# Same-engine ordering and double-buffering in the hand-synchronised sandwich kernel: the `pair` buffer, plus self-waits on the Vector and Scalar engines

A Trainium2 kernel in raw Bass, reviewed for correctness before it was run.

## The reference

~~~python
import numpy as np
import jax
import jax.numpy as jnp
def _softmax(x, axis=-1):
    return jax.nn.softmax(x, axis=axis)
def _gelu(x):
    return jax.nn.gelu(x, approximate=True)
def _silu(x):
    return jax.nn.silu(x)
def _sigmoid(x):
    return jax.nn.sigmoid(x)
def _layernorm(x, axis=-1, eps=1e-05):
    m = jnp.mean(x, axis=axis, keepdims=True)
    v = jnp.var(x, axis=axis, keepdims=True)
    return (x - m) / jnp.sqrt(v + eps)
def _scatter_add(tgt, idx, src, axis=0):
    return tgt.at[idx].add(src)
def _segment_sum(src, seg, n):
    return jax.ops.segment_sum(src, seg, n)
kernel_name = 'mk_sandwich_d1_jaxref_r4_e4b3e1'
def setup_inputs(seed: int=0):
    np.random.seed(seed)
    _w = jnp.asarray
    def _L0_attn_setup():
        import jax, jax.numpy as jnp
        import numpy as np
        LN_EPS = 1e-05
        U_T = 1.0
        key = jax.random.key(seed)
        B, L, D, H = (2, 512, 256, 16)
        dk = D // H
        ks = jax.random.split(key, 4)
        x = jax.random.normal(ks[0], (B, L, D), jnp.float32)
        W_qkv = jax.random.normal(ks[1], (3 * D, D), jnp.float32) / np.sqrt(D)
        W_o = jax.random.normal(ks[2], (D, D), jnp.float32) / np.sqrt(D)
        W_LTM = jax.random.normal(ks[3], (H, dk, dk), jnp.float32) * 0.5
        return {'x': x, 'W_qkv': W_qkv, 'W_o': W_o, 'W_LTM': W_LTM, 'V_gs': jnp.zeros((H,), jnp.float32), 'V_T0': jnp.zeros((H,), jnp.float32), 'beta_tau': jnp.ones((H,), jnp.float32), 'beta_gm': jnp.ones((H,), jnp.float32) * 0.1, 'C_ch': jnp.ones((H,), jnp.float32), 'gamma': jnp.ones((H,), jnp.float32) * 0.1, 'alpha_ppd': jnp.ones((1,), jnp.float32), 'IC_threshold': jnp.ones((1,), jnp.float32)}
    _L0_attn_in = _L0_attn_setup()
    def _L0_ffn_setup():
        import jax, jax.numpy as jnp
        import numpy as np
        import math
        BETA = 0.9
        THRESHOLD = 1.0
        NUM_STEPS = 5
        ALPHA = 2.0
        @jax.custom_vjp
        def spike_fn(u):
            return (u > 0).astype(u.dtype)
        def _spike_fwd(u):
            return (spike_fn(u), u)
        def _spike_bwd(u, g):
            s = jnp.pi / 2.0 * ALPHA * u
            return (g * (ALPHA / 2.0) / (1.0 + s * s),)
        spike_fn.defvjp(_spike_fwd, _spike_bwd)
        key = jax.random.key(seed)
        k1, k2, k3 = jax.random.split(key, 3)
        n_embd = 256
        x = jax.random.normal(k1, (4, 512, n_embd), dtype=jnp.float32)
        W_fc = jax.random.normal(k2, (4 * n_embd, n_embd), dtype=jnp.float32) / math.sqrt(n_embd)
        W_proj = jax.random.normal(k3, (n_embd, 4 * n_embd), dtype=jnp.float32) / math.sqrt(4 * n_embd)
        return {'x': x, 'W_fc': W_fc, 'W_proj': W_proj}
    _L0_ffn_in = _L0_ffn_setup()
    _d = {'L0_attn_x': _L0_attn_in['x'], 'L0_attn_W_qkv': _L0_attn_in['W_qkv'], 'L0_attn_W_o': _L0_attn_in['W_o'], 'L0_attn_W_LTM': _L0_attn_in['W_LTM'], 'L0_attn_V_gs': _L0_attn_in['V_gs'], 'L0_attn_V_T0': _L0_attn_in['V_T0'], 'L0_attn_beta_tau': _L0_attn_in['beta_tau'], 'L0_attn_beta_gm': _L0_attn_in['beta_gm'], 'L0_attn_C_ch': _L0_attn_in['C_ch'], 'L0_attn_gamma': _L0_attn_in['gamma'], 'L0_attn_alpha_ppd': _L0_attn_in['alpha_ppd'], 'L0_attn_IC_threshold': _L0_attn_in['IC_threshold'], 'L0_ffn_W_fc': _L0_ffn_in['W_fc'], 'L0_ffn_W_proj': _L0_ffn_in['W_proj']}
    _x0 = _d['L0_attn_x']
    _d['L0_attn_x'] = jax.random.normal(jax.random.fold_in(jax.random.key(seed), 1), (8, 512, 256), dtype=_x0.dtype)
    del _x0
    return _d
def reference(L0_attn_x, L0_attn_W_qkv, L0_attn_W_o, L0_attn_W_LTM, L0_attn_V_gs, L0_attn_V_T0, L0_attn_beta_tau, L0_attn_beta_gm, L0_attn_C_ch, L0_attn_gamma, L0_attn_alpha_ppd, L0_attn_IC_threshold, L0_ffn_W_fc, L0_ffn_W_proj):
    def _L0_attn_ref(x, W_qkv, W_o, W_LTM, V_gs, V_T0, beta_tau, beta_gm, C_ch, gamma, alpha_ppd, IC_threshold):
        import jax, jax.numpy as jnp
        import numpy as np
        LN_EPS = 1e-05
        U_T = 1.0
        B, L, D = x.shape
        H, dk, _ = W_LTM.shape
        qkv = (x @ W_qkv.T).reshape(B, L, 3, H, dk)
        q, k, v = (qkv[:, :, 0], qkv[:, :, 1], qkv[:, :, 2])
        mu = k.mean(-1, keepdims=True)
        var = ((k - mu) ** 2).mean(-1, keepdims=True)
        k = (k - mu) / jnp.sqrt(var + LN_EPS)
        V_norm = (V_gs[:, None, None] - V_T0[:, None, None] + W_LTM) / U_T
        sp = jax.nn.softplus(V_norm)
        g_ch = beta_tau[:, None, None] * sp
        retention = jnp.exp(-g_ch / C_ch[:, None, None])
        G = beta_gm[:, None, None] * sp * jax.nn.sigmoid(V_norm)
        sign_mask = jnp.tanh(alpha_ppd * (g_ch - IC_threshold))
        coef = gamma[:, None, None] * sign_mask * G
        qL = jnp.moveaxis(q, 1, 0)
        kL = jnp.moveaxis(k, 1, 0)
        vL = jnp.moveaxis(v, 1, 0)
        def step(F, qkv_t):
            q_t, k_t, v_t = qkv_t
            hebbian = jnp.einsum('bhd,bhe->bhde', v_t, k_t)
            F = retention * F + coef * hebbian
            y_t = jnp.einsum('bhde,bhe->bhd', W_LTM + F, q_t)
            return (F, y_t)
        F0 = jnp.zeros((B, H, dk, dk), x.dtype)
        _, yL = jax.lax.scan(step, F0, (qL, kL, vL))
        y = jnp.moveaxis(yL, 0, 1).reshape(B, L, D)
        return y @ W_o.T
    def _L0_ffn_ref(x, W_fc, W_proj):
        import jax, jax.numpy as jnp
        import numpy as np
        import math
        BETA = 0.9
        THRESHOLD = 1.0
        NUM_STEPS = 5
        ALPHA = 2.0
        @jax.custom_vjp
        def spike_fn(u):
            return (u > 0).astype(u.dtype)
        def _spike_fwd(u):
            return (spike_fn(u), u)
        def _spike_bwd(u, g):
            s = jnp.pi / 2.0 * ALPHA * u
            return (g * (ALPHA / 2.0) / (1.0 + s * s),)
        spike_fn.defvjp(_spike_fwd, _spike_bwd)
        h = jnp.square(jax.nn.relu(jnp.einsum('bsd,fd->bsf', x, W_fc)))
        y = jnp.einsum('bsf,df->bsd', h, W_proj)
        def step(mem, _):
            reset = jax.lax.stop_gradient(spike_fn(mem - THRESHOLD))
            mem_new = BETA * mem + y - reset * THRESHOLD
            spk = spike_fn(mem_new - THRESHOLD)
            return (mem_new, spk)
        mem0 = jnp.zeros_like(y)
        _, spks = jax.lax.scan(step, mem0, None, length=NUM_STEPS)
        return jnp.sum(spks, axis=0) / NUM_STEPS
    x = L0_attn_x
    x = x + _layernorm(_L0_attn_ref(_layernorm(x, axis=-1), L0_attn_W_qkv, L0_attn_W_o, L0_attn_W_LTM, L0_attn_V_gs, L0_attn_V_T0, L0_attn_beta_tau, L0_attn_beta_gm, L0_attn_C_ch, L0_attn_gamma, L0_attn_alpha_ppd, L0_attn_IC_threshold), axis=-1)
    x = x + _layernorm(_L0_ffn_ref(_layernorm(x, axis=-1), L0_ffn_W_fc, L0_ffn_W_proj), axis=-1)
    return x
_drawn_inputs = setup_inputs
def setup_inputs(seed=0):
    import zlib
    import numpy as np
    out = dict(_drawn_inputs(seed))
    spreads = {'L0_attn_V_gs': (0.0, 2.0),
     'L0_attn_V_T0': (0.0, 2.0),
     'L0_attn_beta_tau': (1.0, 0.6),
     'L0_attn_beta_gm': (0.10000000149011612, 0.6),
     'L0_attn_C_ch': (1.0, 0.6),
     'L0_attn_gamma': (0.10000000149011612, 0.6)}
    factors = {}
    for name, (base, spread) in spreads.items():
        noise = np.random.default_rng([zlib.crc32(name.encode()), seed]).standard_normal(out[name].shape)
        drawn = base * np.exp(spread * noise) if base else spread * noise
        out[name] = jnp.asarray(drawn.astype(out[name].dtype))
    for name, factor in factors.items():
        out[name] = (out[name] * factor).astype(out[name].dtype)
    return out
~~~

## The kernel before

This version failed with a data race:

~~~text
RaceCondition: Single-core race (core 0)
WRITE(pair) without proper synchronization with prior op READ(pair) which is DVE instruction #87, but this WRITE is only synchronized with DVE instructions through #86.
Prior Instruction I-2098 : DVE TensorScalarPtr wait:S[pair_done]>=1 out=[dt.float32@state_set+1:[[1542, 128], [1, 256]]] in=[dt.float32@ret2_set:[[32, 128], [0, 256]], 0, dt.float32@pair_set:[[512, 128], [1, 256]]] op0=AluOpType.mult reverse0=False op1=AluOpType.add reverse1=False apply_transpose=False is_tensor_scalar_addr=False is_scalar_tensor_tensor=True is_tensor_tensor_scan=True negate_second_output=False 
Current Instruction I-2102 : DVE TensorScalarPtr wait:S[hebb_done]>=2 out=[dt.float32@pair_set:[[512, 128], [1, 256]]] in=[dt.float32@hebb_set+1024:[[2048, 128], [1, 256]], dt.float32@ret_set+8:[[32, 128], [1, 1]], dt.float32@hebb_set+1280:[[2048, 128], [1, 256]]] op0=AluOpType.mult reverse0=False op1=AluOpType.add reverse1=False apply_transpose=False is_tensor_scalar_addr=False is_scalar_tensor_tensor=True is_tensor_tensor_scan=False negate_second_output=False  update:S[pair_done]++1
~~~

~~~python
from contextlib import ExitStack
import numpy as np
import concourse.bass as bass
from concourse import mybir
F32 = mybir.dt.float32
ALU = mybir.AluOpType
ACT = mybir.ActivationFunctionType
AX = mybir.AxisListType
B, L, D, H, DK, F = 8, 512, 256, 16, 16, 1024
P = 128
KT = D // P
HALVES = KT
HH = H // HALVES
C = L // 2
TILES = L // P
FT = F // P
GRP = 4
SLOTS = 16
HS = SLOTS // HALVES
NS = 3
NZ = 8
LN_EPS = 1e-5
STEPS, BETA, THRESHOLD = 5, 0.9, 1.0
def spike_count(y):
    mem, spikes = np.float32(0), 0
    for _ in range(STEPS):
        reset = np.float32(mem - np.float32(THRESHOLD) > 0)
        mem = np.float32(np.float32(BETA) * mem + y) - reset * np.float32(THRESHOLD)
        spikes += int(mem - np.float32(THRESHOLD) > 0)
    return spikes
def spike_drives():
    out = []
    for k in range(1, STEPS + 1):
        low, high = np.float32(0), np.float32(2)
        while np.nextafter(low, high, dtype=np.float32) < high:
            mid = np.float32((low + high) / 2)
            low, high = (mid, high) if spike_count(mid) < k else (low, mid)
        out.append(float(low))
    return out
DRIVES = spike_drives()
def step_features(s):
    j = s % HS
    first = j // 2 + 8 * (j % 2)
    return s // HS, (first, first + 4)
def build(nc, x, w_qkv, w_o, w_fc, w_proj, w_ltm, head_params, shared_params, ident, head_mask, pick, out):
    ctx = ExitStack()
    with ctx:
        def sb(name, shape, dt=F32):
            return ctx.enter_context(nc.sbuf_tensor(name, shape, dt))
        def ps(name, shape):
            return ctx.enter_context(nc.psum_tensor(name, shape, F32))
        def sem(name):
            return ctx.enter_context(nc.semaphore(name))
        wqkv_sb = sb("wqkv_sb", [P, KT, 3 * D])
        wo_sb = sb("wo_sb", [P, HALVES, D])
        wfc_sb = sb("wfc_sb", [P, KT, F])
        wproj_sb = sb("wproj_sb", [P, FT, D])
        pick_sb = sb("pick_sb", [P, DK, P])
        ident_sb = sb("ident_sb", [P, P])
        mask_sb = sb("mask_sb", [P, HH])
        mean_sb = sb("mean_sb", [P, HH])
        wt = sb("wt", [P, HALVES * DK])
        hp = sb("hp", [P, 6, HALVES])
        shp = sb("shp", [P, 2])
        vn = sb("vn", [P, HALVES * DK])
        absv, zt, goc, marg, signm, sp_v, t0, t1, t2 = (
            sb(name, [P, HALVES * DK]) for name in "absv zt goc marg signm sp_v t0 t1 t2".split())
        gvt = sb("gvt", [P, HALVES])
        rch = sb("rch", [P, HALVES])
        ret = sb("ret", [P, HALVES * DK])
        ret2 = sb("ret2", [P, HALVES * DK])
        coef = sb("coef", [P, HALVES * DK])
        coefr = sb("coefr", [P, HALVES * DK])
        wblk = sb("wblk", [P, HALVES, DK, HH])
        cblk = sb("cblk", [P, HALVES, DK, HH])
        summer = sb("summer", [P, 2, HALVES, 4, GRP, 4 * HH])
        eps_sb = sb("eps_sb", [P, 2])
        ksum = sb("ksum", [P, KT, H])
        stats = [sb(f"stats{i}", [P, TILES, 6]) for i in range(4)]
        moments = [sb(f"moments{i}", [P, 3, TILES]) for i in range(4)]
        dev = [sb(f"dev{i}", [P, TILES]) for i in range(4)]
        rdev = [sb(f"rdev{i}", [P, TILES]) for i in range(4)]
        nmr = [sb(f"nmr{i}", [P, TILES]) for i in range(4)]
        xa = sb("xa", [P, TILES, D])
        xr = sb("xr", [P, TILES, D])
        xn = sb("xn", [P, TILES, D])
        xt = sb("xt", [P, KT, L])
        kc = sb("kc", [P, L])
        ksq = sb("ksq", [P, L])
        kdev = sb("kdev", [P, TILES * HH])
        krd = sb("krd", [P, TILES * HH])
        krx = sb("krx", [P, TILES * HH, DK])
        kf = sb("kf", [P, HALVES, L])
        qf = sb("qf", [P, HALVES, L])
        vf = sb("vf", [P, HALVES, L])
        qk = sb("qk", [P, HALVES, C])
        dv = sb("dv", [P, HALVES, C])
        hebb = sb("hebb", [P, 2, 2, L])
        pair = sb("pair", [P, 2, C])
        state = sb("state", [P, NS, 2, C + 1])
        prod = sb("prod", [P, NZ, 2, L])
        yt = sb("yt", [P, HALVES, L])
        oo = sb("oo", [P, TILES, D])
        on = sb("on", [P, TILES, D])
        x1 = sb("x1", [P, TILES, D])
        x1k = sb("x1k", [P, TILES, D])
        x1n = sb("x1n", [P, TILES, D])
        x1t = sb("x1t", [P, KT, L])
        hr = sb("hr", [P, 2, L])
        ht = sb("ht", [P, FT, L])
        yf = sb("yf", [P, TILES, D])
        spk = sb("spk", [P, TILES, D])
        sn = sb("sn", [P, TILES, D])
        res = sb("res", [P, TILES, D])
        p_rep = [ps(f"p_rep{i}", [P, 2, L]) for i in range(2)]
        p_y = [ps(f"p_y{i}", [P, L]) for i in range(HALVES)]
        p_a = ps("p_a", [P, L])
        p_c = ps("p_c", [P, L])
        S = {name: sem(name) for name in """
            x_in params_in tables_in weights_in again_in out_done keep_done
            setup_ready setup_exp centred tables_done setup_step
            n1_stats n1_diff n1_var n1_dev n1_step n1_done  xt_turned xt_done
            k_proj k_sq k_var k_dev k_rdev k_spread k_scale k_done  v_proj v_done  q_proj q_done
            qk_done own_sum dv_done
            rep_done hebb_done pair_done state_done prod_done sum_done y_copied y_done
            o_proj o_done n2_stats n2_diff n2_var n2_dev n2_step n2_done x1_done
            n3_stats n3_diff n3_var n3_dev n3_step n3_done  x1_turned x1t_done
            up_done relu_done h_done down_done yf_done
            spike_step n4_stats n4_diff n4_var n4_dev n4_step n4_done res_done""".split()}
        def wait(eng, name, value):
            if not isinstance(value, int) or value > 0:
                eng.wait_ge(S[name], value)
        def run(eng, iteration):
            iteration(0, True, False, False, True)
            iteration(1, True, True, False, True)
            with eng.Fori(2, B - 1) as g:
                iteration(g, True, True, True, True)
            iteration(B - 1, True, True, True, False)
            iteration(B, False, True, True, False)
            iteration(B + 1, False, False, True, False)
        def cols(u):
            at = (u % 2) * C + (u // 2) * P
            return slice(at, at + P)
        def x_tiles(a, b):
            return a[bass.ds(b * L, L), :].rearrange("(c p i) d -> p c i d", c=2, i=2)
        def tiles(t):
            return t[:, :, :].rearrange("p (c i) d -> p c i d", c=2)
        block = ctx.enter_context(nc.Block())
        @block.sync
        def _(sp):
            sp.dma_start(tiles(xa), x_tiles(x, 0)).then_inc(S["x_in"], 16)
            sp.dma_start(ident_sb[:, :], ident).then_inc(S["tables_in"], 16)
            sp.dma_start(wqkv_sb[:, :, :], w_qkv.rearrange("(t p) n -> p t n", p=P)).then_inc(S["tables_in"], 16)
            sp.dma_start(mask_sb[:, :], head_mask).then_inc(S["tables_in"], 16)
            sp.dma_start(wt[:, :], w_ltm).then_inc(S["params_in"], 16)
            sp.dma_start(hp[:, :, :], head_params).then_inc(S["params_in"], 16)
            sp.dma_start(shp[:, :], shared_params).then_inc(S["params_in"], 16)
            sp.dma_start(pick_sb[:, :, :], pick).then_inc(S["weights_in"], 16)
            sp.dma_start(wo_sb[:, :, :], w_o.rearrange("(t p) n -> p t n", p=P)).then_inc(S["weights_in"], 16)
            sp.dma_start(wfc_sb[:, :, :], w_fc.rearrange("(t p) n -> p t n", p=P)).then_inc(S["weights_in"], 16)
            sp.dma_start(wproj_sb[:, :, :], w_proj.rearrange("(t p) n -> p t n", p=P)).then_inc(S["weights_in"], 16)
            def iteration(g, now, before, two_before, after):
                if after:
                    wait(sp, "n1_done", TILES * (g + 1))
                    sp.dma_start(tiles(xa), x_tiles(x, g + 1)).then_inc(S["x_in"], 16)
                if before:
                    wait(sp, "x1_done", g - 1)
                    sp.dma_start(tiles(xr), x_tiles(x, g - 1)).then_inc(S["again_in"], 16)
                if two_before:
                    wait(sp, "res_done", g - 1)
                    sp.dma_start(x_tiles(out, g - 2), tiles(res)).then_inc(S["out_done"], 16)
                if before:
                    wait(sp, "x1_done", g)
                    sp.dma_start(x1k[:, :, :], x1[:, :, :]).then_inc(S["keep_done"], 16)
            run(sp, iteration)
            wait(sp, "out_done", 16 * B)
        @block.tensor
        def _(pe):
            def turn_x(b, t):
                wait(pe, "dv_done", 2 * b - 1)
                wait(pe, "xt_done", KT * b + t)
                wait(pe, "n1_done", TILES * (b + 1))
                for u in range(TILES):
                    last = pe.matmul(p_a[:, cols(u)], xn[:, u, t * P:(t + 1) * P], ident_sb[:, :],
                                     start=True, stop=True)
                last.then_inc(S["xt_turned"], 1)
            def project(b, first_col, done):
                for t in range(KT):
                    last = pe.matmul(p_a[:, :], wqkv_sb[:, t, first_col:first_col + P], xt[:, t, :],
                                     start=(t == 0), stop=(t == KT - 1))
                last.then_inc(S[done], 1)
            def project_k(b, half):
                wait(pe, "xt_done", KT * (b + 1))
                wait(pe, "k_done", 2 * b + half)
                project(b, D + half * P, "k_proj")
            def project_v(b, half):
                wait(pe, "k_dev", 2 * b + half + 1)
                wait(pe, "dv_done", 2 * b)
                project(b, 2 * D + half * P, "v_proj")
            def project_q(b, half):
                wait(pe, "v_done", 2 * b + half + 1)
                project(b, half * P, "q_proj")
            def key_variance(b, half):
                wait(pe, "k_sq", 2 * b + half + 1)
                for u in range(TILES):
                    last = pe.matmul(p_a[:, u * HH:(u + 1) * HH], ksq[:, u * P:(u + 1) * P], mean_sb[:, :],
                                     start=True, stop=True)
                last.then_inc(S["k_var"], 1)
            def key_scale(b, half):
                wait(pe, "k_spread", 2 * b + half + 1)
                wait(pe, "q_done", 2 * b + half + 1)
                for u in range(TILES):
                    scale = krx[:, u * HH:(u + 1) * HH, :].rearrange("p h e -> p (h e)")
                    last = pe.matmul(p_a[:, u * P:(u + 1) * P], scale, ident_sb[:, :], start=True, stop=True)
                last.then_inc(S["k_scale"], 1)
            def own_update(b, half, after):
                wait(pe, "qk_done", 2 * b + half + 1)
                if half == 0:
                    wait(pe, "k_done", 2 * b + 2)
                else:
                    wait(pe, "dv_done", 2 * b + 1)
                    if after:
                        wait(pe, "k_dev", 2 * b + 3)
                pe.matmul(p_a[:, 0:C], cblk[:, half, :, :].rearrange("p d h -> p (d h)"), qk[:, half, :],
                          start=True, stop=True).then_inc(S["own_sum"], 1)
            def replicate(b, s):
                half, features = step_features(s)
                wait(pe, "hebb_done", SLOTS * b + s - 1)
                if s % HS == 0:
                    wait(pe, "v_done", 2 * b + half + 1)
                for i, d in enumerate(features):
                    last = pe.matmul(p_rep[s % 2][:, i, :], pick_sb[:, d, :], vf[:, half, :], start=True, stop=True)
                last.then_inc(S["rep_done"], 1)
            def sums(b, m):
                half, dl = m // 4, m % 4
                if dl == 0:
                    wait(pe, "y_copied", 2 * (b - 1) + half + 1)
                    wait(pe, "q_done", 2 * b + half + 1)
                    pe.matmul(p_y[half][:, :], wblk[:, half, :, :].rearrange("p d h -> p (d h)"), qf[:, half, :],
                              start=True, stop=False, skip_group_check=True)
                wait(pe, "prod_done", SLOTS * b + 2 * m + 2)
                for i in range(2):
                    for grp in range(GRP):
                        s = 2 * m + grp // 2
                        last = pe.matmul(p_y[half][32 * grp:32 * grp + 32, i * C:(i + 1) * C],
                                         summer[:, i, half, dl, grp, :], prod[:, s % NZ, grp % 2, i * C:(i + 1) * C],
                                         start=False, stop=(dl == 3), skip_group_check=True)
                last.then_inc(S["sum_done"], 1)
            def project_out(b, t):
                wait(pe, "relu_done", FT * b)
                wait(pe, "o_done", 2 * b + t)
                wait(pe, "y_done", 2 * (b + 1))
                for i in range(2):
                    for half in range(HALVES):
                        last = pe.matmul(p_c[:, i * D:(i + 1) * D], yt[:, half, cols(2 * t + i)], wo_sb[:, half, :],
                                         start=(half == 0), stop=(half == HALVES - 1))
                last.then_inc(S["o_proj"], 1)
            def turn_x1(b, t):
                wait(pe, "o_done", 2 * (b + 1))
                wait(pe, "yf_done", TILES * b)
                wait(pe, "x1t_done", KT * b + t)
                wait(pe, "n3_done", TILES * (b + 1))
                for u in range(TILES):
                    last = pe.matmul(p_c[:, u * P:(u + 1) * P], x1n[:, u, t * P:(t + 1) * P], ident_sb[:, :],
                                     start=True, stop=True)
                last.then_inc(S["x1_turned"], 1)
            def up(b, f):
                wait(pe, "x1t_done", KT * (b + 1))
                wait(pe, "relu_done", FT * b + f)
                for t in range(KT):
                    last = pe.matmul(p_c[:, :], wfc_sb[:, t, f * P:(f + 1) * P], x1t[:, t, :],
                                     start=(t == 0), stop=(t == KT - 1))
                last.then_inc(S["up_done"], 1)
            def down(b, u, next_too):
                wait(pe, "h_done", FT * (b + 1))
                if next_too:
                    wait(pe, "o_done", 2 * (b + 2))
                wait(pe, "yf_done", TILES * b + u)
                for f in range(FT):
                    last = pe.matmul(p_c[:, 0:D], ht[:, f, u * P:(u + 1) * P], wproj_sb[:, f, :],
                                     start=(f == 0), stop=(f == FT - 1))
                last.then_inc(S["down_done"], 1)
            wait(pe, "tables_in", 48)
            turn_x(0, 0)
            turn_x(0, 1)
            wait(pe, "centred", 2)
            project_k(0, 0)
            key_variance(0, 0)
            project_v(0, 0)
            project_q(0, 0)
            key_scale(0, 0)
            wait(pe, "weights_in", 64)
            replicate(0, 0)
            wait(pe, "tables_done", 1)
            def iteration(g, now, before, two_before, after):
                for s in range(SLOTS):
                    if now and s < SLOTS - 1:
                        replicate(g, s + 1)
                    if now:
                        if s == 0: project_k(g, 1)
                        if s == 1: key_variance(g, 1)
                        if s == 2: project_v(g, 1)
                        if s == 3: project_q(g, 1)
                        if s == 4: key_scale(g, 1)
                        if s == 5: own_update(g, 0, after)
                    if two_before and s < 5:
                        up(g - 2, 3 + s)
                    if before and s == 6:
                        project_out(g - 1, 0)
                        project_out(g - 1, 1)
                    if after:
                        if s == 7: turn_x(g + 1, 0)
                        if s == 7: turn_x(g + 1, 1)
                        if s == 8: project_k(g + 1, 0)
                        if s == 9: key_variance(g + 1, 0)
                    if now and s == 9:
                        own_update(g, 1, after)
                    if after:
                        if s == 10: project_v(g + 1, 0)
                        if s == 11: project_q(g + 1, 0)
                        if s == 13: key_scale(g + 1, 0)
                    if two_before and 7 <= s < 7 + TILES:
                        down(g - 2, s - 7, before)
                    if before and s == 12:
                        turn_x1(g - 1, 0)
                        turn_x1(g - 1, 1)
                    if before and s >= 13:
                        up(g - 1, s - 13)
                    if before and s in (1, 3):
                        sums(g - 1, 6 + s // 2)
                    if now and s >= 5 and s % 2:
                        sums(g, (s - 5) // 2)
                    if after and s == SLOTS - 1:
                        replicate(g + 1, 0)
            run(pe, iteration)
        @block.scalar
        def _(act):
            wait(act, "setup_ready", 1)
            nc.scalar.activation(zt[:, :], absv[:, :], ACT.Exp, scale=-1.0).then_inc(S["setup_exp"], 1)
            wait(act, "setup_ready", 2)
            nc.scalar.activation(ret[:, :], goc[:, :], ACT.Exp, scale=-1.0)
            nc.scalar.activation(signm[:, :], marg[:, :], ACT.Tanh).then_inc(S["setup_exp"], 1)
            def deviation(n, b):
                wait(act, f"n{n}_var", b + 1)
                eps = eps_sb[:, 1:2] if n == 4 else eps_sb[:, 0:1]
                nc.scalar.activation(dev[n - 1][:, :], moments[n - 1][:, 2, :], ACT.Sqrt, bias=eps,
                                     scale=1.0 / D).then_inc(S[f"n{n}_dev"], 1)
            def norm(n, b, src, dst, used, count):
                wait(act, f"n{n}_step", 2 * (b + 1))
                wait(act, used, count)
                for u in range(TILES):
                    nc.scalar.activation(dst[:, u, :], src[:, u, :], ACT.Identity, scale=rdev[n - 1][:, u:u + 1],
                                         bias=nmr[n - 1][:, u:u + 1]).then_inc(S[f"n{n}_done"], 1)
            def copy(src, dst, ready, count, done):
                wait(act, ready, count)
                nc.scalar.copy(dst, src).then_inc(S[done], 1)
            def norm1(b):
                norm(1, b, xa, xn, "xt_turned", KT * b)
            def copy_xt(b):
                for t in range(KT):
                    copy(p_a[:, :], xt[:, t, :], "xt_turned", KT * b + t + 1, "xt_done")
            def square_k(b, half):
                wait(act, "k_proj", 2 * b + half + 1)
                wait(act, "k_done", 2 * b + half)
                nc.scalar.copy(kc[:, :], p_a[:, :])
                nc.scalar.activation(ksq[:, :], p_a[:, :], ACT.Square).then_inc(S["k_sq"], 1)
            def key_deviation(b, half):
                wait(act, "k_var", 2 * b + half + 1)
                nc.scalar.activation(kdev[:, :], p_a[:, 0:TILES * HH], ACT.Sqrt, bias=eps_sb[:, 0:1]).then_inc(
                    S["k_dev"], 1)
            def copy_v(b, half):
                copy(p_a[:, :], vf[:, half, :], "v_proj", 2 * b + half + 1, "v_done")
            def copy_q(b, half):
                wait(act, "prod_done", SLOTS * (b - 1) + HS * (half + 1))
                copy(p_a[:, :], qf[:, half, :], "q_proj", 2 * b + half + 1, "q_done")
            def copy_y(b, half):
                wait(act, "o_proj", 2 * b)
                copy(p_y[half][:, :], yt[:, half, :], "sum_done", HS * b + 4 * (half + 1), "y_copied")
            def copy_o(b, t):
                copy(p_c[:, :], oo[:, 2 * t:2 * t + 2, :].rearrange("p u d -> p (u d)"), "o_proj", 2 * b + t + 1,
                     "o_done")
            def copy_x1t(b):
                for t in range(KT):
                    copy(p_c[:, :], x1t[:, t, :], "x1_turned", KT * b + t + 1, "x1t_done")
            def hidden(b, f):
                wait(act, "up_done", FT * b + f + 1)
                nc.scalar.activation(hr[:, f % 2, :], p_c[:, :], ACT.Relu).then_inc(S["relu_done"], 1)
                wait(act, "relu_done", FT * b + f + 1)
                nc.scalar.activation(ht[:, f, :], hr[:, f % 2, :], ACT.Square).then_inc(S["h_done"], 1)
            def copy_yf(b, u):
                wait(act, "spike_step", STEPS * b)
                copy(p_c[:, 0:D], yf[:, u, :], "down_done", TILES * b + u + 1, "yf_done")
            deviation(1, 0)
            norm1(0)
            copy_xt(0)
            square_k(0, 0)
            key_deviation(0, 0)
            copy_v(0, 0)
            copy_q(0, 0)
            def iteration(g, now, before, two_before, after):
                b, b1, b2 = g + 1, g - 1, g - 2
                for s in range(SLOTS):
                    if now:
                        if s == 0: square_k(g, 1)
                        if s == 1: key_deviation(g, 1)
                        if s == 2: copy_v(g, 1)
                        if s == 3: copy_q(g, 1)
                    if before and s == 4: copy_y(b1, 1)
                    if two_before and s < 5: hidden(b2, 3 + s)
                    if after and s == 4: deviation(1, b)
                    if after and s == 5: norm1(b)
                    if before and s == 6:
                        copy_o(b1, 0)
                        copy_o(b1, 1)
                    if after and s == 7: copy_xt(b)
                    if before and s == 8:
                        deviation(2, b1)
                        norm(2, b1, oo, on, "x1_done", b1)
                    if after and s == 8: square_k(b, 0)
                    if after and s == 9: key_deviation(b, 0)
                    if two_before and 7 <= s < 7 + TILES: copy_yf(b2, s - 7)
                    if after and s == 10: copy_v(b, 0)
                    if before and s == 11:
                        deviation(3, b1)
                        norm(3, b1, x1, x1n, "x1_turned", KT * b1)
                    if after and s == 11: copy_q(b, 0)
                    if now and s == 12: copy_y(g, 0)
                    if before and s == 12: copy_x1t(b1)
                    if two_before and s == 13:
                        deviation(4, b2)
                        norm(4, b2, spk, sn, "res_done", b2)
                    if before and s >= 13: hidden(b1, s - 13)
            run(act, iteration)
        @block.vector
        def _(dve):
            v = nc.vector
            steps = [0]
            def step(ins):
                steps[0] += 1
                ins.then_inc(S["setup_step"], 1)
                dve.wait_ge(S["setup_step"], steps[0])
            def statistics(n, b, src, ready, count):
                wait(dve, ready, count)
                for u in range(TILES):
                    last = v.bn_stats(stats[n - 1][:, u, :], src[:, u, :])
                last.then_inc(S[f"n{n}_stats"], 1)
                wait(dve, f"n{n}_stats", b + 1)
                st, mo = stats[n - 1], moments[n - 1]
                v.tensor_tensor(mo[:, 0, :], st[:, :, 1], st[:, :, 4], ALU.add)
                v.tensor_tensor(mo[:, 1, :], st[:, :, 1], st[:, :, 4], ALU.subtract).then_inc(S[f"n{n}_diff"], 1)
                v.tensor_tensor(mo[:, 2, :], st[:, :, 2], st[:, :, 5], ALU.add).then_inc(S[f"n{n}_diff"], 1)
                wait(dve, f"n{n}_diff", 3 * b + 1)
                v.scalar_tensor_tensor(mo[:, 1, :], mo[:, 1, :], D / 4, mo[:, 1, :], ALU.mult, ALU.mult).then_inc(
                    S[f"n{n}_diff"], 1)
                wait(dve, f"n{n}_diff", 3 * (b + 1))
                v.tensor_tensor(mo[:, 2, :], mo[:, 2, :], mo[:, 1, :], ALU.add).then_inc(S[f"n{n}_var"], 1)
            def scales(n, b):
                wait(dve, f"n{n}_dev", b + 1)
                wait(dve, f"n{n}_done", TILES * b)
                v.reciprocal(rdev[n - 1][:, :], dev[n - 1][:, :]).then_inc(S[f"n{n}_step"], 1)
                wait(dve, f"n{n}_step", 2 * b + 1)
                v.scalar_tensor_tensor(nmr[n - 1][:, :], moments[n - 1][:, 0, :], -0.5, rdev[n - 1][:, :], ALU.mult,
                                       ALU.mult).then_inc(S[f"n{n}_step"], 1)
            def key_reciprocal(b, half):
                wait(dve, "k_dev", 2 * b + half + 1)
                v.reciprocal(krd[:, :], kdev[:, :]).then_inc(S["k_rdev"], 1)
                wait(dve, "k_rdev", 2 * b + half + 1)
                v.tensor_copy(krx[:, :, :], krd[:, :].unsqueeze(2).broadcast_to([P, TILES * HH, DK])).then_inc(
                    S["k_spread"], 1)
            def norm_k(b, half):
                wait(dve, "k_scale", 2 * b + half + 1)
                wait(dve, "qk_done", 2 * (b - 1) + half + 1)
                v.tensor_tensor(kf[:, half, :], p_a[:, :], kc[:, :], ALU.mult).then_inc(S["k_done"], 1)
            def own_value(b, half):
                wait(dve, "own_sum", 2 * b + half + 1)
                v.tensor_tensor(dv[:, half, :], p_a[:, 0:C], vf[:, half, 0:C], ALU.mult).then_inc(S["dv_done"], 1)
            def add_own(b, half):
                wait(dve, "y_copied", 2 * b + half + 1)
                wait(dve, "dv_done", 2 * b + half + 1)
                v.tensor_tensor(yt[:, half, 0:C], yt[:, half, 0:C], dv[:, half, :], ALU.add).then_inc(S["y_done"], 1)
            def hebbian(b, s):
                wait(dve, "rep_done", SLOTS * b + s + 1)
                if s % HS == 0:
                    wait(dve, "k_done", 2 * b + s // HS + 1)
                key = kf[:, s // HS, :].unsqueeze(1).broadcast_to([P, 2, L])
                v.tensor_tensor(hebb[:, s % 2, :, :], p_rep[s % 2][:, :, :], key, ALU.mult).then_inc(
                    S["hebb_done"], 1)
            def pairs(b, s):
                half, features = step_features(s)
                wait(dve, "hebb_done", SLOTS * b + s + 1)
                for i, d in enumerate(features):
                    r = half * DK + d
                    v.scalar_tensor_tensor(pair[:, i, :], hebb[:, s % 2, i, 0:C], ret[:, r:r + 1],
                                           hebb[:, s % 2, i, C:L], ALU.mult, ALU.add).then_inc(S["pair_done"], 1)
            def states(b, s):
                half, features = step_features(s)
                wait(dve, "prod_done", SLOTS * b + s + 1 - NS)
                for i, d in enumerate(features):
                    r = half * DK + d
                    wait(dve, "pair_done", 2 * (SLOTS * b + s) + i + 1)
                    last = v.tensor_tensor_scan(state[:, s % NS, i, 1:C + 1], ret2[:, r:r + 1].broadcast_to([P, C]),
                                                pair[:, i, :], 0.0, ALU.mult, ALU.add)
                last.then_inc(S["state_done"], 1)
            def spikes(b, j):
                if j == 0:
                    wait(dve, "yf_done", TILES * (b + 1))
                    wait(dve, "n4_done", TILES * b)
                    v.tensor_scalar(spk[:, :, :], yf[:, :, :], DRIVES[0], None, ALU.is_gt).then_inc(
                        S["spike_step"], 1)
                else:
                    wait(dve, "spike_step", STEPS * b + j)
                    v.scalar_tensor_tensor(spk[:, :, :], yf[:, :, :], DRIVES[j], spk[:, :, :], ALU.is_gt,
                                           ALU.add).then_inc(S["spike_step"], 1)
            v.memset(eps_sb[:, 0:1], LN_EPS)
            v.memset(eps_sb[:, 1:2], LN_EPS * STEPS ** 2)
            for r in range(NS):
                v.memset(state[:, r, :, 0:1], 0.0)
            step(v.memset(summer[:, :, :, :, :, :], 0.0))
            statistics(1, 0, xa, "x_in", 16)
            wait(dve, "params_in", 48)
            step(v.tensor_tensor(gvt[:, :], hp[:, 0, :], hp[:, 1, :], ALU.subtract))
            for half in range(HALVES):
                hs = slice(half * DK, (half + 1) * DK)
                last = v.tensor_scalar(vn[:, hs], wt[:, hs], gvt[:, half:half + 1], None, ALU.add)
            step(last)
            step(v.tensor_scalar(absv[:, :], vn[:, :], -1.0, None, ALU.mult))
            v.tensor_tensor(absv[:, :], absv[:, :], vn[:, :], ALU.max).then_inc(S["setup_ready"], 1)
            wait(dve, "setup_exp", 1)
            step(v.tensor_scalar(t0[:, :], zt[:, :], 2.0, None, ALU.add))
            step(v.reciprocal(t0[:, :], t0[:, :]))
            step(v.tensor_tensor(t0[:, :], t0[:, :], zt[:, :], ALU.mult))
            step(v.tensor_tensor(t1[:, :], t0[:, :], t0[:, :], ALU.mult))
            step(v.tensor_scalar(t2[:, :], t1[:, :], 1.0 / 15, None, ALU.mult))
            for n in (13, 11, 9, 7, 5, 3):
                step(v.scalar_tensor_tensor(t2[:, :], t2[:, :], 1.0 / n, t1[:, :], ALU.add, ALU.mult))
            step(v.scalar_tensor_tensor(t2[:, :], t2[:, :], 1.0, t0[:, :], ALU.add, ALU.mult))
            step(v.tensor_scalar(t2[:, :], t2[:, :], 2.0, None, ALU.mult))
            step(v.scalar_tensor_tensor(sp_v[:, :], vn[:, :], 0.0, t2[:, :], ALU.max, ALU.add))
            step(v.reciprocal(rch[:, :], hp[:, 4, :]))
            for half in range(HALVES):
                hs = slice(half * DK, (half + 1) * DK)
                step(v.tensor_scalar(t0[:, hs], sp_v[:, hs], hp[:, 2, half:half + 1], None, ALU.mult))
                v.tensor_scalar(goc[:, hs], t0[:, hs], rch[:, half:half + 1], None, ALU.mult)
                last = v.tensor_scalar(marg[:, hs], t0[:, hs], shp[:, 1:2], shp[:, 0:1], ALU.subtract, ALU.mult)
            last.then_inc(S["setup_ready"], 1)
            scales(1, 0)
            wait(dve, "tables_in", 48)
            kw = wqkv_sb[:, :, D:2 * D].rearrange("p t (h e) -> p t h e", e=DK)
            v.tensor_scalar(mean_sb[:, :], mask_sb[:, :], 1.0 / DK, None, ALU.mult)
            for t in range(KT):
                last = v.tensor_reduce(ksum[:, t, :], kw[:, t, :, :], AX.X, ALU.add)
            step(last)
            step(v.tensor_scalar(ksum[:, :, :], ksum[:, :, :], 1.0 / DK, None, ALU.mult))
            for t in range(KT):
                v.tensor_tensor(kw[:, t, :, :], kw[:, t, :, :], ksum[:, t, :].unsqueeze(2).broadcast_to([P, H, DK]),
                                ALU.subtract).then_inc(S["centred"], 1)
            step(v.tensor_scalar(t1[:, :], zt[:, :], 1.0, None, ALU.add))
            step(v.reciprocal(t1[:, :], t1[:, :]))
            step(v.scalar_tensor_tensor(t2[:, :], vn[:, :], 0.0, zt[:, :], ALU.is_ge, ALU.max))
            step(v.tensor_tensor(t1[:, :], t1[:, :], t2[:, :], ALU.mult))
            for half in range(HALVES):
                hs = slice(half * DK, (half + 1) * DK)
                step(v.scalar_tensor_tensor(t0[:, hs], sp_v[:, hs], hp[:, 3, half:half + 1], t1[:, hs], ALU.mult,
                                            ALU.mult))
            wait(dve, "setup_exp", 2)
            for half in range(HALVES):
                hs = slice(half * DK, (half + 1) * DK)
                step(v.scalar_tensor_tensor(coef[:, hs], signm[:, hs], hp[:, 5, half:half + 1], t0[:, hs], ALU.mult,
                                            ALU.mult))
            v.tensor_tensor(ret2[:, :], ret[:, :], ret[:, :], ALU.mult)
            step(v.tensor_tensor(coefr[:, :], coef[:, :], ret[:, :], ALU.mult))
            key_reciprocal(0, 0)
            norm_k(0, 0)
            mask = mask_sb[:, :].unsqueeze(1)
            for half in range(HALVES):
                hs = slice(half * DK, (half + 1) * DK)
                for weight, to in ((wt, wblk), (coef, cblk)):
                    v.tensor_tensor(to[:, half, :, :], mask.broadcast_to([P, DK, HH]),
                                    weight[:, hs].unsqueeze(2).broadcast_to([P, DK, HH]), ALU.mult)
                for i, weight in enumerate((coefr, coef)):
                    for dl in range(4):
                        by_group = weight[:, hs].rearrange("p (g l) -> p g l", g=GRP)[:, :, dl]
                        last = v.tensor_tensor(summer[:, i, half, dl, :, dl * HH:(dl + 1) * HH],
                                               mask.broadcast_to([P, GRP, HH]),
                                               by_group.unsqueeze(2).broadcast_to([P, GRP, HH]), ALU.mult)
            last.then_inc(S["tables_done"], 1)
            wait(dve, "tables_done", 1)
            def iteration(g, now, before, two_before, after):
                b, b1, b2 = g + 1, g - 1, g - 2
                for s in range(SLOTS):
                    ends = (g, s - 1) if s > 0 else (g - 1, SLOTS - 1)
                    ending = now if s > 0 else before
                    if ending: pairs(*ends)
                    if now: hebbian(g, s)
                    if ending: states(*ends)
                    if now and s == 2: key_reciprocal(g, 1)
                    if after and s == 4: statistics(1, b, xa, "x_in", 16 * (b + 1))
                    if before and s == 4: add_own(b1, 1)
                    if now and s == 5: norm_k(g, 1)
                    if after and s == 5: scales(1, b)
                    if now and s == 6: own_value(g, 0)
                    if before and s == 7: statistics(2, b1, oo, "o_done", 2 * (b1 + 1))
                    if before and s == 8: scales(2, b1)
                    if after and s == 10: key_reciprocal(b, 0)
                    if now and s == 10: own_value(g, 1)
                    if before and s == 10: statistics(3, b1, x1, "x1_done", b1 + 1)
                    if before and s == 11: scales(3, b1)
                    if two_before and s in (10, 11, 12):
                        for j in {10: (0,), 11: (1, 2), 12: (3, 4)}[s]:
                            spikes(b2, j)
                    if now and s == 12: add_own(g, 0)
                    if two_before and s == 12: statistics(4, b2, spk, "spike_step", STEPS * (b2 + 1))
                    if two_before and s == 13: scales(4, b2)
                    if after and s == 13: norm_k(b, 0)
            run(dve, iteration)
        @block.gpsimd
        def _(pool):
            p = nc.gpsimd
            def read(b, s):
                wait(pool, "state_done", SLOTS * b + s + 1)
                wait(pool, "sum_done", HS * b + s // 2 - 3)
                if s % HS == 0:
                    wait(pool, "q_done", 2 * b + s // HS + 1)
                for i in range(2):
                    last = p.tensor_tensor(prod[:, s % NZ, :, i * C:(i + 1) * C], state[:, s % NS, :, i:i + C],
                                           qf[:, s // HS, i * C:(i + 1) * C].unsqueeze(1).broadcast_to([P, 2, C]),
                                           ALU.mult)
                last.then_inc(S["prod_done"], 1)
            def query_key(b, half):
                wait(pool, "k_done", 2 * b + half + 1)
                wait(pool, "q_done", 2 * b + half + 1)
                wait(pool, "dv_done", 2 * (b - 1) + half + 1)
                p.tensor_tensor(qk[:, half, :], qf[:, half, 0:C], kf[:, half, 0:C], ALU.mult).then_inc(
                    S["qk_done"], 1)
            def add_attention(b):
                wait(pool, "n2_done", TILES * (b + 1))
                wait(pool, "again_in", 16 * (b + 1))
                wait(pool, "n3_done", TILES * b)
                wait(pool, "keep_done", 16 * b)
                p.tensor_tensor(x1[:, :, :], on[:, :, :], xr[:, :, :], ALU.add).then_inc(S["x1_done"], 1)
            def add_feed_forward(b):
                wait(pool, "n4_done", TILES * (b + 1))
                wait(pool, "keep_done", 16 * (b + 1))
                wait(pool, "out_done", 16 * b)
                p.tensor_tensor(res[:, :, :], sn[:, :, :], x1k[:, :, :], ALU.add).then_inc(S["res_done"], 1)
            def iteration(g, now, before, two_before, after):
                for s in range(SLOTS):
                    if s > 0 and now: read(g, s - 1)
                    if s == 0 and before: read(g - 1, SLOTS - 1)
                    if now and s == 2: query_key(g, 0)
                    if now and s == 7: query_key(g, 1)
                    if before and s == 9: add_attention(g - 1)
                    if two_before and s == 14: add_feed_forward(g - 2)
            run(pool, iteration)
def constants():
    ident = np.eye(P, dtype=np.float32)
    head_of = np.arange(P) // DK
    head_mask = (head_of[:, None] == np.arange(HH)[None, :]).astype(np.float32)
    pick = np.zeros((P, DK, P), np.float32)
    for d in range(DK):
        pick[d * HH + head_of, d, np.arange(P)] = 1.0
    return ident, head_mask, pick
def kernel(**inputs):
    import concourse.bacc as _bacc
    from concourse import mybir as _mybir
    from concourse.bass_utils import run_bass_kernel_spmd as _run
    a = {k: np.asarray(v) for k, v in inputs.items()}
    def by_value_feature(w):
        return w.reshape(HALVES, HH, DK, -1).transpose(0, 2, 1, 3).reshape(D, -1)
    w_qkv = a["L0_attn_W_qkv"]
    w_qkv = np.concatenate([w_qkv[:2 * D], by_value_feature(w_qkv[2 * D:])]).T
    w_o = by_value_feature(a["L0_attn_W_o"].T)
    w_ltm = a["L0_attn_W_LTM"].reshape(HALVES, HH, DK, DK).transpose(1, 3, 0, 2).reshape(P, HALVES * DK)
    names = ["V_gs", "V_T0", "beta_tau", "beta_gm", "C_ch", "gamma"]
    by_head = np.stack([a["L0_attn_" + n].reshape(HALVES, HH).T for n in names], 1)
    head_params = np.repeat(by_head, DK, 0)
    shared = np.broadcast_to(np.concatenate([a["L0_attn_alpha_ppd"], a["L0_attn_IC_threshold"]])[None], (P, 2))
    ident, head_mask, pick = constants()
    given = {
        "x": a["L0_attn_x"].reshape(B * L, D), "w_qkv": w_qkv, "w_o": w_o, "w_fc": a["L0_ffn_W_fc"].T,
        "w_proj": a["L0_ffn_W_proj"].T, "w_ltm": w_ltm, "head_params": head_params, "shared_params": shared,
        "ident": ident, "head_mask": head_mask, "pick": pick,
    }
    nc = _bacc.Bacc("TRN2", target_bir_lowering=False, num_devices=1)
    arrays, args = {}, []
    for name, value in given.items():
        value = np.ascontiguousarray(value)
        arrays[f"in_{name}"] = value
        args.append(nc.dram_tensor(f"in_{name}", value.shape, _mybir.dt.from_np(value.dtype),
                                   kind="ExternalInput").ap())
    out = nc.dram_tensor("out", (B * L, D), _mybir.dt.float32, kind="ExternalOutput").ap()
    build(nc, *args, out)
    r = _run(nc, [arrays], core_ids=[0])
    return r.results[0]["out"].reshape(B, L, D)
~~~

## The change

The earlier version let a Vector instruction overwrite `pair` while an earlier scan on the same engine could still be reading it. This version gives `pair` two slots indexed by `s % 2` and makes each refill wait for the scan of two slots earlier. It applies the same treatment wherever one engine overwrites a buffer that it had itself read: `hebb`, `kf`, `dv`, the statistics and moments, `oo` and `hr`. Each new wait names a count that the same engine has already produced earlier in its program, so the overlap between batches is kept.

~~~diff
--- before.py
+++ after.py
@@ -95,9 +95,9 @@
         vf = sb("vf", [P, HALVES, L])
         qk = sb("qk", [P, HALVES, C])
         dv = sb("dv", [P, HALVES, C])
         hebb = sb("hebb", [P, 2, 2, L])
-        pair = sb("pair", [P, 2, C])
+        pair = sb("pair", [P, 2, 2, C])
         state = sb("state", [P, NS, 2, C + 1])
         prod = sb("prod", [P, NZ, 2, L])
         yt = sb("yt", [P, HALVES, L])
         oo = sb("oo", [P, TILES, D])
@@ -376,15 +376,17 @@
             def copy_y(b, half):
                 wait(act, "o_proj", 2 * b)
                 copy(p_y[half][:, :], yt[:, half, :], "sum_done", HS * b + 4 * (half + 1), "y_copied")
             def copy_o(b, t):
+                wait(act, "n2_done", TILES * b)
                 copy(p_c[:, :], oo[:, 2 * t:2 * t + 2, :].rearrange("p u d -> p (u d)"), "o_proj", 2 * b + t + 1,
                      "o_done")
             def copy_x1t(b):
                 for t in range(KT):
                     copy(p_c[:, :], x1t[:, t, :], "x1_turned", KT * b + t + 1, "x1t_done")
             def hidden(b, f):
                 wait(act, "up_done", FT * b + f + 1)
+                wait(act, "h_done", FT * b + f - 1)
                 nc.scalar.activation(hr[:, f % 2, :], p_c[:, :], ACT.Relu).then_inc(S["relu_done"], 1)
                 wait(act, "relu_done", FT * b + f + 1)
                 nc.scalar.activation(ht[:, f, :], hr[:, f % 2, :], ACT.Square).then_inc(S["h_done"], 1)
             def copy_yf(b, u):
@@ -440,12 +442,14 @@
                 ins.then_inc(S["setup_step"], 1)
                 dve.wait_ge(S["setup_step"], steps[0])
             def statistics(n, b, src, ready, count):
                 wait(dve, ready, count)
+                wait(dve, f"n{n}_var", b)
                 for u in range(TILES):
                     last = v.bn_stats(stats[n - 1][:, u, :], src[:, u, :])
                 last.then_inc(S[f"n{n}_stats"], 1)
                 wait(dve, f"n{n}_stats", b + 1)
+                wait(dve, f"n{n}_step", 2 * b)
                 st, mo = stats[n - 1], moments[n - 1]
                 v.tensor_tensor(mo[:, 0, :], st[:, :, 1], st[:, :, 4], ALU.add)
                 v.tensor_tensor(mo[:, 1, :], st[:, :, 1], st[:, :, 4], ALU.subtract).then_inc(S[f"n{n}_diff"], 1)
                 v.tensor_tensor(mo[:, 2, :], st[:, :, 2], st[:, :, 5], ALU.add).then_inc(S[f"n{n}_diff"], 1)
@@ -469,38 +473,42 @@
                     S["k_spread"], 1)
             def norm_k(b, half):
                 wait(dve, "k_scale", 2 * b + half + 1)
                 wait(dve, "qk_done", 2 * (b - 1) + half + 1)
+                wait(dve, "hebb_done", SLOTS * (b - 1) + HS * (half + 1))
                 v.tensor_tensor(kf[:, half, :], p_a[:, :], kc[:, :], ALU.mult).then_inc(S["k_done"], 1)
             def own_value(b, half):
                 wait(dve, "own_sum", 2 * b + half + 1)
+                wait(dve, "y_done", 2 * (b - 1) + half + 1)
                 v.tensor_tensor(dv[:, half, :], p_a[:, 0:C], vf[:, half, 0:C], ALU.mult).then_inc(S["dv_done"], 1)
             def add_own(b, half):
                 wait(dve, "y_copied", 2 * b + half + 1)
                 wait(dve, "dv_done", 2 * b + half + 1)
                 v.tensor_tensor(yt[:, half, 0:C], yt[:, half, 0:C], dv[:, half, :], ALU.add).then_inc(S["y_done"], 1)
             def hebbian(b, s):
                 wait(dve, "rep_done", SLOTS * b + s + 1)
+                wait(dve, "pair_done", 2 * (SLOTS * b + s - 1))
                 if s % HS == 0:
                     wait(dve, "k_done", 2 * b + s // HS + 1)
                 key = kf[:, s // HS, :].unsqueeze(1).broadcast_to([P, 2, L])
                 v.tensor_tensor(hebb[:, s % 2, :, :], p_rep[s % 2][:, :, :], key, ALU.mult).then_inc(
                     S["hebb_done"], 1)
             def pairs(b, s):
                 half, features = step_features(s)
                 wait(dve, "hebb_done", SLOTS * b + s + 1)
+                wait(dve, "state_done", SLOTS * b + s - 1)
                 for i, d in enumerate(features):
                     r = half * DK + d
-                    v.scalar_tensor_tensor(pair[:, i, :], hebb[:, s % 2, i, 0:C], ret[:, r:r + 1],
+                    v.scalar_tensor_tensor(pair[:, s % 2, i, :], hebb[:, s % 2, i, 0:C], ret[:, r:r + 1],
                                            hebb[:, s % 2, i, C:L], ALU.mult, ALU.add).then_inc(S["pair_done"], 1)
             def states(b, s):
                 half, features = step_features(s)
                 wait(dve, "prod_done", SLOTS * b + s + 1 - NS)
                 for i, d in enumerate(features):
                     r = half * DK + d
                     wait(dve, "pair_done", 2 * (SLOTS * b + s) + i + 1)
                     last = v.tensor_tensor_scan(state[:, s % NS, i, 1:C + 1], ret2[:, r:r + 1].broadcast_to([P, C]),
-                                                pair[:, i, :], 0.0, ALU.mult, ALU.add)
+                                                pair[:, s % 2, i, :], 0.0, ALU.mult, ALU.add)
                 last.then_inc(S["state_done"], 1)
             def spikes(b, j):
                 if j == 0:
                     wait(dve, "yf_done", TILES * (b + 1))
~~~

## The check

The check is the build for the chip, then a run in the instruction-level simulator with its race detector on. The run must end, and the outputs must be finite and agree with the reference within bounds. The ways it can end:

A. it passes
B. a data race: two accesses to the same memory (SBUF, PSUM or DRAM) that nothing orders, a PSUM bank conflict among them
C. a semaphore race: a wait that different increments can meet, or an increment or clear that is not ordered with a wait and can change what the wait sees
D. deadlock or hang: instructions wait on each other for ever, whether the build finds the cycle, the simulator stops, or the run times out
E. NaN or inf turns up in an output or on the way
F. wrong values: finite, but they differ from the reference by more than the check allows
G. a read of memory that was never written or still holds another tile's data, or an access out of bounds
H. the build refuses the kernel: no space, an operand or instruction that the hardware rules do not allow, or a check of the builder such as low-precision accumulation
I. the chip stops the program with an error

## The review, before the run

The reported race shows that the checker wants semaphore order even between two Vector instructions. The Trainium skill's VectorE page likewise says that the per-op DRAIN does not make a same-engine read-after-write safe. The main risk is a remaining same-engine hazard.

**Vector engine**
- `pair`: `pairs(b, s)` waits `state_done >= 16b+s-1`, the count after `states(b, s-2)`. The increment sits on the second scan, so both reads are covered. Sixteen slots per batch keep the parity across batches.
- `hebb`: `hebbian` waits `pair_done >= 2(16b+s-1)`, so every `pairs` through slot s-2 is done. At s=0 that is 32b-2, which is slot 14 of the previous batch and the right buffer.
- `kf`: `norm_k` waits `hebb_done >= 16(b-1)+8(half+1)`, plus `qk_done` for the Pool reader.
- `dv`: `own_value` waits for the matching `y_done`.
- `stats` and `moments`: `n{n}_var >= b` covers the last read of `stats`. `n{n}_step >= 2b` covers the `nmr` read and, through `n{n}_dev`, the Scalar read.
- `krd`, `krx`: ordered through `k_dev`, then Scalar's `k_done` wait, then the previous `norm_k`.
- `state`: three slots; `prod_done >= 16b+s-2` is the read of slot s-3.
- `spk`: `n4_done` covers the previous statistics and normalisation.

**Scalar engine**
- `hr`: `h_done >= 8b+f-1` is the Square of f-2.
- `oo`: `n2_done >= 4b` is the previous normalisation.
- `kc`, `ksq`, `kdev`: ordered through `k_done`.
- `ht`, `x1t`, `xt`: reused only after a PE increment that follows the last PE reader in program order.
- `vf`: `project_v` waits `dv_done >= 2b`.
- `qf`: `copy_q` waits `prod_done`; the PE reader precedes `project_q`.
- `yt`: `copy_y` waits `o_proj >= 2b`.

**PSUM**
- `p_a` was followed through project_k, variance, v, q, scale, own_update(0), turn_x, next project_k, next variance, own_update(1) and project_v. Each PE write waits for the previous reader's count. For example, `own_update(g, 1)` waits `k_dev >= 2g+3` when a next batch exists and `dv_done >= 2g+1` always.
- `p_c` was followed through up, project_out, down, turn_x1 and up. The `relu_done`, `h_done`, `o_done`, `yf_done` and `x1t_done` waits close every handover, including the last pass with `next_too` false.
- `p_y` is gated by `y_copied`, and `p_rep` by `hebb_done >= 16b+s-1`. The PSUM tensors fill all eight banks and share none.

**Pool and DMA**
- `prod` has eight slots. `sum_done >= 8b+s//2-3` is exactly the sum that used slot s-8.
- `x1k`: the store's `res_done` wait precedes the refill in SP order.
- `xa`, `xr`, `x1` and `res` are each guarded by their reader's semaphore.

**Deadlock**
All added waits are on the waiting engine's own increments, and each increment lies earlier in program order. A walk of slots 0–15 through all engines found no cycle. The tightest spot, slot 10, holds: `own_value(g, 1)` precedes `spikes`, so `project_v`, `down` and `copy_yf` can proceed. The drain iterations B and B+1 close. Zero counts in the dynamic loop are met at once.

**Space**
`pair` grows by 2 KiB per partition. The total is about 202.5 KB, against roughly 213 KB usable (about 208 KiB, by the skill's SBUF page).

**Values**
The even/odd recurrence, `summer` group layout, softplus series, key normalisation and output-row permutation match the reference. `state` column 0 is cleared before use. The spike thresholds come from the same fp32 recurrence; a few elements near a threshold could flip from rounding.

**Least trust**
The later slots and the dynamic loop were never reached by the failed run, which stopped at slot 2 of batch 0. The partition-group accumulation in `sums` and the interleaved `prod` writes, whose bounding ranges overlap though their bytes do not, are therefore checked here only by reading. Spike rounding is the other doubt.

Chances: A 0.76, B 0.08, C 0.01, D 0.03, E 0.01, F 0.07, G 0.01, H 0.02, I 0.01.

Forecast: A.

## The result

The version failed with a data race.

~~~text
RaceCondition: Single-core race (core 0)
WRITE(state) without proper synchronization with prior op READ(state) which is Pool instruction #38, but this WRITE is only synchronized with Pool instructions through #35.
Prior Instruction I-3621 :  PL TensorTensor wait:S[sum_done]>=4 out=[dt.float32@prod_set+7168:[[8192, 128], [512, 2], [1, 256]]] in=[dt.float32@state_set:[[1542, 128], [257, 2], [1, 256]], dt.float32@qf_set+512:[[1024, 128], [0, 2], [1, 256]]] op=AluOpType.mult 
Current Instruction I-2374 : DVE TensorScalarPtr wait:S[pair_done]>=33 out=[dt.float32@state_set+1:[[1542, 128], [1, 256]]] in=[dt.float32@ret2_set:[[32, 128], [0, 256]], 0, dt.float32@pair_set:[[1024, 128], [1, 256]]] op0=AluOpType.mult reverse0=False op1=AluOpType.add reverse1=False apply_transpose=False is_tensor_scalar_addr=False is_scalar_tensor_tensor=True is_tensor_tensor_scan=True negate_second_output=False 
~~~

## The repair

A later version passed the same check. Against the failing version:

~~~diff
--- before.py
+++ after.py
@@ -17,7 +17,7 @@
 GRP = 4
 SLOTS = 16
 HS = SLOTS // HALVES
-NS = 3
+NS = 4
 NZ = 8
 LN_EPS = 1e-5
 STEPS, BETA, THRESHOLD = 5, 0.9, 1.0
~~~

## Why

The fault is in the slot numbering of `state`, which the change did not touch. `NS = 3`, `SLOTS = 16`, and the buffer is chosen by the slot within the batch: `state[:, s % NS, i, 1:C + 1]`. The guard in `states` counts slots over all batches: `wait(dve, "prod_done", SLOTS * b + s + 1 - NS)`. The guard is right only if the slot that last used the buffer lies at least NS slots back in the whole sequence.

Inside a batch that holds. Across the batch boundary it fails, because 16 is not a multiple of 3. Slot 15 uses buffer 15 % 3 = 0, and slot 0 of the next batch also uses buffer 0. Two neighbouring slots share one buffer.

The message decodes to this pair.
- The Pool instruction writes `prod_set+7168`, which is `prod` index 7 (7 × 1024). It reads `qf_set+512`, which is half 1, and waits `sum_done>=4`. From `HS * b + s // 2 - 3` that gives b = 0, s = 15. It is the first of the two multiplies of `read(0, 15)`, reading buffer 0.
- The DVE instruction waits `pair_done>=33`. From `2 * (SLOTS * b + s) + i + 1` that is batch 1, slot 0, i = 0, writing buffer 0.

Its guard is `prod_done >= 16 + 0 + 1 - 3 = 14`, which is met once `read(0, 13)` ends. The buffer's reader is slot 15, which brings the count to 16.

The Pool program agrees. After the second multiply of `read(0, 13)` come the two of `read(0, 14)` and then the first of `read(0, 15)`, three instructions later. The message says #38 against #35.

No other path closes the gap. `prod_done` is waited on nowhere else in the Vector program. The PE steps before `replicate(1, 1)` have waited for `prod_done` no higher than 12, in `sums(0, 5)`.

Only slot 0 of each later batch is short. Slot 1 uses buffer 1, last read at slot 13, and its guard of 15 covers that. Slot 2 uses buffer 2, last read at slot 14, and its guard of 16 covers that.

The repair is `NS = 4`. Four divides 16, so `s % NS` equals the running slot number modulo 4. Slot 15 now uses buffer 3. Slot 0 of batch 1 uses buffer 0, last read at slot 12, and the guard becomes 16 + 0 + 1 - 4 = 13, the count after `read(0, 12)`.

This cures the fault, because the guard now names the real last reader for every slot that reuses a buffer. The memset loop over `range(NS)` clears column 0 of the extra buffer, and the extra buffer costs 2 × 257 × 4 = 2056 bytes per partition. The repaired version passed.

Keeping three buffers and raising the guard at slot 0 to `SLOTS * b` would also order the pair by this arithmetic (not run).

The `pair`, `hebb`, `kf`, `dv`, statistics, `oo` and `hr` changes have nothing to do with this race. The earlier version already had `NS = 3` and the same guard. Its run stopped at `pair` in batch 0, before any batch boundary. The evidence does not settle which of the other added waits the checker would have demanded.

## On a chip

It could do harm on a chip: by the code, if Pool lags, the scan of batch 1 slot 0 overwrites the state that slot 15 of batch 0 is still to multiply by `qf`, and the attention output of that batch comes out wrong. The Trainium skill's architecture page says that engines run independently unless a semaphore orders them and that unsynchronised access to the same memory is a real hazard. Whether real timing would let DVE get that far ahead is not shown.

## The review in hindsight

The step that went wrong is "`state`: three slots; `prod_done >= 16b+s-2` is the read of slot s-3." The count is right, but the review took it for granted that slot s-3 in the running order is the last user of buffer `s % 3`. At s = 0 the running slot before by three is slot 13 of the previous batch, which uses buffer 13 % 3 = 1. Buffer 0 was last used by slot 15.

The review made the needed check for `pair`: "Sixteen slots per batch keep the parity across batches." It also worked `hebb` out at s = 0. The same question put to `state`, whether 3 divides 16, shows the gap from `NS = 3`, `SLOTS = 16`, `s % NS` and the guard `SLOTS * b + s + 1 - NS`.

The "Least trust" paragraph rightly noted that the failed run had not reached the later slots or the dynamic loop, but it pointed at `sums`, `prod` and spike rounding instead of the batch boundary.

## What to carry to other kernels

When a buffer index is taken modulo N from a counter that restarts each trip, while its guard counts over all trips, check that N divides the trip length. If it does not, list the last few slots of one trip and the first few of the next with their buffers, and compare each guard with the true last reader. After a race that stopped a run early, check every rotating buffer across the first trip boundary, since the earlier run says nothing about what comes after it.
